# A change to a kernel

A Trainium2 kernel in Tile for eight cores. Each change is traced through the code before it is run; then its result is given, and at the end why.

## The inputs

From the reference program:

~~~python
kernel_name = 'mk_sandwich_d1_jaxref_r8_d90a60'
_drawn_inputs = setup_float32
def setup_float32(seed: int=0):
    np.random.seed(seed)
    _w = jnp.asarray
    def _L0_attn_setup():
        import jax, jax.numpy as jnp
        import numpy as np
        B, S, D = (2, 256, 128)
        H, P = (16, 64)
        NUM_OUT = 128
        key = jax.random.key(0)
        ks = jax.random.split(key, 9)
        sc = 0.05
        return {'x': jax.random.normal(ks[0], (B, S, D), jnp.float32), 'q_w': jax.random.normal(ks[1], (H, P, D), jnp.float32) * sc, 'q_b': jax.random.normal(ks[2], (H, 1, P), jnp.float32) * sc, 'k_w': jax.random.normal(ks[3], (H, P, D), jnp.float32) * sc, 'k_b': jax.random.normal(ks[4], (H, 1, P), jnp.float32) * sc, 'v_w': jax.random.normal(ks[5], (H, P, D), jnp.float32) * sc, 'v_b': jax.random.normal(ks[6], (H, 1, P), jnp.float32) * sc, 'l_w': jax.random.normal(ks[7], (NUM_OUT, P * H), jnp.float32) * sc, 'l_b': jax.random.normal(ks[8], (1, NUM_OUT), jnp.float32) * sc}
    _L0_attn_in = _L0_attn_setup()
    def _L0_ffn_setup():
        import jax, jax.numpy as jnp
        import numpy as np
        B, S, D, FF, E, L = (8, 256, 128, 512, 16, 4)
        def _unipool_layer(xt, router, W1, W2):
            logits = xt @ router
            probs = jax.nn.softmax(logits, axis=-1)
            w = jnp.max(probs, axis=-1)
            idx = jnp.argmax(probs, axis=-1)
            def body(acc, params):
                w1, w2, i = params
                h = jax.nn.silu(xt @ w1) @ w2
                sel = jnp.where(idx == i, w, 0.0)
                return (acc + sel[:, None] * h, None)
            out, _ = jax.lax.scan(body, jnp.zeros_like(xt), (W1, W2, jnp.arange(W1.shape[0])))
            return out
        key = jax.random.key(0)
        k0, k1, k2, k3 = jax.random.split(key, 4)
        x = jax.random.normal(k0, (B, S, D), dtype=jnp.float32)
        routers = jax.random.normal(k1, (L, D, E), dtype=jnp.float32) * 0.02
        W1 = jax.random.normal(k2, (E, D, FF), dtype=jnp.float32) * 0.02
        W2 = jax.random.normal(k3, (E, FF, D), dtype=jnp.float32) * 0.02
        return {'x': x, 'routers': routers, 'W1': W1, 'W2': W2}
    _L0_ffn_in = _L0_ffn_setup()
    _d = {'L0_attn_x': _L0_attn_in['x'], 'L0_attn_q_w': _L0_attn_in['q_w'], 'L0_attn_q_b': _L0_attn_in['q_b'], 'L0_attn_k_w': _L0_attn_in['k_w'], 'L0_attn_k_b': _L0_attn_in['k_b'], 'L0_attn_v_w': _L0_attn_in['v_w'], 'L0_attn_v_b': _L0_attn_in['v_b'], 'L0_attn_l_w': _L0_attn_in['l_w'], 'L0_attn_l_b': _L0_attn_in['l_b'], 'L0_ffn_routers': _L0_ffn_in['routers'], 'L0_ffn_W1': _L0_ffn_in['W1'], 'L0_ffn_W2': _L0_ffn_in['W2']}
    _x0 = _d['L0_attn_x']
    _d['L0_attn_x'] = jax.random.normal(jax.random.fold_in(jax.random.key(0), 1), (4, 512, 128), dtype=_x0.dtype)
    del _x0
    return _d
def setup_float32(seed=0):
    import zlib
    import numpy as np
    out = dict(_drawn_inputs(seed))
    spreads = {}
    factors = {'L0_attn_q_b': 8.0,
     'L0_attn_k_b': 3.369,
     'L0_ffn_routers': 8.0,
     'L0_ffn_W1': 8.0,
     'L0_ffn_W2': 8.0}
    for name, (base, spread) in spreads.items():
        noise = np.random.default_rng([zlib.crc32(name.encode()), seed]).standard_normal(out[name].shape)
        drawn = base * np.exp(spread * noise) if base else spread * noise
        out[name] = jnp.asarray(drawn.astype(out[name].dtype))
    for name, factor in factors.items():
        out[name] = (out[name] * factor).astype(out[name].dtype)
    return out
def setup_inputs():
    return {k: jnp.asarray(v).astype(jnp.bfloat16) for k, v in setup_float32(0).items()}
~~~

## The kernel

This version passes the check below. Parts that the changes do not touch are left out, as marked.

~~~python
from concourse import bass, mybir
from concourse.libnrt import (
    PhysicalAddress,
    get_dma_mask_from_physical,
    logical_to_physical_core_id,
)
from concourse.kernels.custom_comms.operand import DstId, remote_transfer
from concourse.masks import make_identity
F32 = mybir.dt.float32
F32R = mybir.dt.float32r
BF = mybir.dt.bfloat16
F16 = mybir.dt.float16
I32 = mybir.dt.int32
A = mybir.ActivationFunctionType
ALU = mybir.AluOpType
X = mybir.AxisListType.X
PSUM = bass.MemoryType.PSUM
def input_shard_spec():
    return {
        "L0_attn_x": (("core_a", "core_b"), None, None),
        "L0_attn_q_w": ("hbm", None, None),
        "L0_attn_k_w": ("hbm", None, None),
        "L0_attn_v_w": ("hbm", None, None),
        "L0_attn_q_b": ("hbm", None, None),
        "L0_attn_k_b": ("hbm", None, None),
        "L0_attn_v_b": ("hbm", None, None),
# ... lines 27 to 33 stand in the diff
    for i in range(n):
        nc.vector.bn_stats(out=st[:, i, :], in_=x[:, i, :])
    for i in range(n):
# ... lines 37 to 45 stand in the diff
    ps = arm.pa.phys
    free = get_dma_mask_from_physical(ps, pd) & ~taken
    mine = [e for e in range(16) if free >> e & 1][:n_engines]
    assert len(mine) == n_engines
    pa = PhysicalAddress.from_phys(pd)
    return [DstId(rid=pa.rid, pnc=pa.pnc)], sum(1 << e for e in mine)
def kernel(tc, ins, outs):
    nc = tc.nc
    x_in = ins["L0_attn_x"]
    out = outs[0]
    with tc.sbuf_pool(name="per", bufs=1) as per, tc.manual_schedule():
        xb = per.tile([128, 4, 128], BF, name="xb")
        nc.sync.dma_start(out=xb[:].rearrange("p (h j) d -> p h j d", h=2),
                          in_=x_in[:, :, :].rearrange("b (h p j) d -> p (b h) j d", h=2, p=128))
        wq = per.tile([128, 4, 128], BF, name="wq")
        wk = per.tile([128, 4, 128], BF, name="wk")
# ... lines 62 to 75 stand in the diff
        for i in range(4):
            e = slice(4 * i, 4 * i + 4)
            nc.sync.dma_start(out=W[:, e, 0:512], in_=ins["L0_ffn_W1"][e, :, :].rearrange("e d f -> d e f"))
            for c in range(4):
                nc.sync.dma_start(out=W[:, e, 512 + c * 128 : 640 + c * 128], in_=ins["L0_ffn_W2"][e, c * 128 : c * 128 + 128, :].rearrange("e p d -> p e d"))
        mhalf = per.tile([128, 4], F32, name="mhalf")
        nc.vector.memset(mhalf[:], -0.5)
        idf = per.tile([128, 128], F32, name="idf")
# ... lines 84 to 110 stand in the diff
            xh = at.tile([128, 512], BF, name="xh")
# ... lines 112 to 154 stand in the diff
                qh, ql, kh, kl = qks[p]
                kc = slice(kt * 128, kt * 128 + 128)
                ss = ps_s(), ps_s()
                for i, (kk, qq) in enumerate(((kh, qh), (kl, qh), (kh, ql))):
                    for s, lo in zip(ss, (0, 64)):
                        nc.tensor.matmul(s[:], kk[lo : lo + 64, kc], qq[lo : lo + 64, :], start=(i == 0), stop=(i == 2))
                nm = at.tile([128, 2], F32, name="nm", tag="nm", bufs=4)
                z = at.tile([128, 2], F32, name="z", tag="z", bufs=4)
                es = [at.tile([128, 512], F32R, name="e", tag="e", bufs=8) for _ in ss]
                for i, s in enumerate(ss):
                    nc.vector.tensor_reduce(out=nm[:, i : i + 1], in_=s[:], op=ALU.max, axis=X, negate=True)
                    nc.scalar.activation(out=es[i][:], in_=s[:], func=A.Exp, bias=nm[:, i : i + 1], accum_out=z[:, i : i + 1])
                st[g] = (z, es)
            def vscale(g):
                p, kt = divmod(g, 4)
# ... lines 170 to 227 stand in the diff
            for arm in tc.SwitchCoreId([mybir.EngineType.Pool], n=512):
                rank = arm.logical % 8
                h = rank & 1
# ... lines 231 to 238 stand in the diff
                    taken |= mask
                    tr.append(remote_transfer(dst_ids=ids, dma_engine_mask=mask, remote_sem=cc.sems[0].sem, src=src, dst=dst))
# ... lines 241 to 261 stand in the diff
            cc.remote_dma_broadcast_einops(every[:], yb[:].rearrange("p j d -> p (j d)"), remote_sem=cc.sems[0], repeat="R p f -> S p R f")
            cc.wait_inc(cc.sems[0], 16, acquire=[every[:]])
        ov = out[:, :, :].rearrange("b (h p j) d -> p (b h) (j d)", h=2, p=128)
        nc.sync.dma_start(out=ov[:, 0:4, :], in_=every[:, 0:4, :])
        nc.scalar.dma_start(out=ov[:, 4:8, :], in_=every[:, 4:8, :])
def moe_consts(tc, nc, per, idf):
    c = {}
    ones = per.tile([128, 128], BF, name="c_ones")
    nc.gpsimd.memset(ones[:], 1.0)
    su = per.tile([128, 128], BF, name="c_su")
    nc.gpsimd.memset(su[:], 1.0)
    nc.gpsimd.affine_select(out=su[:], in_=su[:], pattern=[[1, 128]], base=0, channel_multiplier=-1,
                            compare_op=ALU.is_gt, fill=0.0)
    m4 = per.tile([128, 128], BF, name="c_m4")
    nc.gpsimd.tensor_scalar(out=m4[:], in0=idf[:], scalar1=-4096.0, scalar2=None, op0=ALU.mult)
    idh = per.tile([128, 128], F16, name="c_idh")
    nc.gpsimd.tensor_copy(idh[:], idf[:])
    onesh = per.tile([128, 128], F16, name="c_onesh")
    nc.gpsimd.memset(onesh[:], 1.0)
    ti = per.tile([128, 512], I32, name="c_ti")
    ce = per.tile([1, 16], BF, name="c_ce")
    nc.gpsimd.iota(ti[0:1, 0:16], pattern=[[256, 16]], base=2048, channel_multiplier=0)
    nc.gpsimd.tensor_copy(ce[:], ti[0:1, 0:16])
    desc = per.tile([128, 16], F32, name="c_desc")
    nc.gpsimd.iota(ti[:, 0:16], pattern=[[-1, 16]], base=16, channel_multiplier=0)
    nc.gpsimd.tensor_copy(desc[:], ti[:, 0:16])
    krow = per.tile([128, 512], F16, name="c_krow")
    nc.gpsimd.iota(ti[:].rearrange("p (e i) -> p e i", i=C), pattern=[[256, 16], [1, C]], base=-2048, channel_multiplier=0)
    nc.gpsimd.tensor_copy(krow[:], ti[:])
    pi = per.tile([128, 2], I32, name="c_pi")
    nc.gpsimd.iota(pi[:, 0:1], pattern=[[0, 1]], base=0, channel_multiplier=1)
    nc.vector.tensor_scalar(out=pi[:, 1:2], in0=pi[:, 0:1], scalar1=31, scalar2=None, op0=ALU.bitwise_and)
    pf = per.tile([128, 3], F32, name="c_pf")
    nc.vector.tensor_copy(pf[:, 0:2], pi[:])
    nc.vector.tensor_tensor(out=pf[:, 2:3], in0=pf[:, 0:1], in1=pf[:, 1:2], op=ALU.subtract)
    kcol = per.tile([128, 4], F32, name="c_kcol")
    for g in range(4):
        nc.vector.scalar_tensor_tensor(out=kcol[:, g : g + 1], in0=pf[:, 2:3], scalar=8.0, in1=pf[:, 1:2], op0=ALU.mult, op1=ALU.add)
        nc.vector.tensor_scalar(out=kcol[:, g : g + 1], in0=kcol[:, g : g + 1], scalar1=1024.0 * g - 2048.0, scalar2=None, op0=ALU.add)
    o32 = per.tile([128, 128], BF, name="c_o32")
    nc.gpsimd.memset(o32[:], 1.0 / 32)
    cb = per.tile([1, 16], BF, name="c_cb")
    nc.gpsimd.memset(cb[:], -33.0 / 64)
    srow = per.tile([128, 8, 16], F32, name="c_srow")
    kaddr = per.tile([128, 8], F32, name="c_kaddr")
    irow = per.tile([128, 32], F32, name="c_irow")
    nc.gpsimd.iota(ti[:, 0:128].rearrange("p (s e) -> p s e", e=16), pattern=[[1, 8], [0, 16]], base=0, channel_multiplier=0)
    nc.gpsimd.tensor_copy(srow[:], ti[:, 0:128].rearrange("p (s e) -> p s e", e=16))
    nc.gpsimd.iota(ti[:, 0:8], pattern=[[32, 8]], base=32 - 2048, channel_multiplier=0)
    nc.gpsimd.tensor_copy(kaddr[:], ti[:, 0:8])
    nc.gpsimd.iota(ti[:, 0:32], pattern=[[1, 32]], base=0, channel_multiplier=0)
    nc.gpsimd.tensor_copy(irow[:], ti[:, 0:32])
    magic = per.tile([128, 16], F32, name="c_magic")
    nc.vector.memset(magic[:], 12582912.0)
    c.update(ones=ones, su=su, m4=m4, idh=idh, onesh=onesh, ce=ce, desc=desc, krow=krow, kcol=kcol, magic=magic, o32=o32, cb=cb, srow=srow, kaddr=kaddr, irow=irow)
    return c
def moe(tc, nc, xt, W, wr, idf, cst, xout, nlayers=4):
    with tc.sbuf_pool(name="moe", bufs=1) as mp, tc.tile_pool(name="mps", bufs=1, space=PSUM) as pp:
        def sb(shape, dt, name, bufs=2):
            return mp.tile(shape, dt, name=name, tag=name, bufs=bufs)
        def pz(shape=(128, 512)):
            return pp.tile(list(shape), F32, name="pz", tag="pz", bufs=3)
        def mm(out, lhsT, rhs, start, stop, **kw):
            nc.tensor.matmul(out, lhsT, rhs, start=start, stop=stop, skip_group_check=True, **kw)
        px = pp.tile([128, 256], F32, name="pXT", tag="pXT")
        for t in range(2):
            nc.tensor.transpose(px[:, t * 128 : t * 128 + 128], xt[:, t, :], idf[:])
        xTh = sb([128, 256], BF, "xTh")
        xTl = sb([128, 256], F16, "xTl")
        nc.scalar.copy(xTh[:], px[:, 0:256])
        nc.vector.tensor_tensor(out=xTl[:], in0=px[:, 0:256], in1=xTh[:], op=ALU.subtract)
        xkh = sb([128, 2, 128], BF, "xkh")
        xkl = sb([128, 2, 128], F16, "xkl")
        nc.scalar.copy(xkh[:], xt[:])
        nc.vector.tensor_tensor(out=xkl[:], in0=xt[:], in1=xkh[:], op=ALU.subtract)
        wprev = None
        pending = None
        for l in range(nlayers):
            pr = pp.tile([128, 512], F32, name="pR", tag="pR")
            pkb = pr[:, 256:512]
            pl = pr[:, 0:32].rearrange("p (t e) -> p t e", t=2)
            pk = pr[:, 32:64].rearrange("p (t e) -> p t e", t=2)
            pc = pr[:, 64:80]
            pkc = pr[:, 80:82]
            for t in range(2):
                c = slice(t * 128, t * 128 + 128)
# ... lines 348 to 352 left out
            for t in range(2):
                nc.vector.scalar_tensor_tensor(out=ew[:, t, :], in0=pl[:, t, :], scalar=mx[:, t : t + 1], in1=cst["desc"][:], op0=ALU.is_equal, op1=ALU.mult)
# ... lines 355 to 357 left out
            nc.vector.tensor_tensor(out=raw[:], in0=cst["desc"][:].unsqueeze(1).to_broadcast([128, 2, 16]),
                                    in1=m2[:].unsqueeze(2).to_broadcast([128, 2, 16]), op=ALU.is_equal)
            d = sb([128, 2, 16], F32, "d")
            nc.vector.tensor_tensor(out=d[:], in0=pl, in1=mx[:].unsqueeze(2).to_broadcast([128, 2, 16]), op=ALU.subtract)
            if pending is not None:
                pending()
            for t in range(2):
                mm(pk[:, t, :], cst["ones"][0:1, :], cst["ce"][:], t == 0, False)
            for t in range(2):
                mm(pk[:, t, :], cst["m4"][:], raw[:, t, :], False, False)
                if t:
                    mm(pk[:, t, :], cst["ones"][:], raw[:, 0, :], False, False)
                mm(pk[:, t, :], cst["su"][:], raw[:, t, :], False, True)
            mm(pc, cst["ones"][0:1, :], cst["cb"][:], True, False)
            for t in range(2):
                mm(pc, cst["o32"][:], raw[:, t, :], False, t == 1)
            key = sb([128, 2], F32, "key")
            nc.vector.tensor_reduce(out=key[:], in_=pk, op=ALU.min, axis=X)
            P = sb([128, 2, 768], BF, "P")
            for t in range(2):
                nc.vector.tensor_scalar(out=P[:, t, 0:512], in0=cst["krow"][:], scalar1=key[:, t : t + 1], scalar2=None, op0=ALU.is_equal)
            gh = pz()
            gl = pz()
            for (gg, src) in ((gh, xkh), (gl, xkl)):
                for t in range(2):
                    mm(gg[:], src[:, t, :], P[:, t, 0:512], t == 0, t == 1)
            xgh = sb([128, 768], BF, "xgh")
            xgl = sb([128, 768], F16, "xgl")
            nc.scalar.copy(xgh[:, 0:512], gh[:])
            nc.scalar.copy(xgl[:, 0:512], gl[:])
            cm = sb([128, 16], F32, "cm")
            nc.vector.tensor_scalar(out=cm[:], in0=pc, scalar1=-31.0 / 64, scalar2=12582912.0, op0=ALU.max, op1=ALU.add)
            ov = sb([128, 16], F32, "ov")
            nc.vector.tensor_tensor_scan(out=ov[:], data0=cm[:], data1=cst["magic"][:], initial=0.0, op0=ALU.add, op1=ALU.subtract)
            ovb = ov[:].unsqueeze(1).to_broadcast([128, 8, 16])
            le = sb([128, 8, 16], F32, "le")
            nc.vector.tensor_tensor(out=le[:], in0=ovb, in1=cst["srow"][:], op=ALU.is_le)
            es = sb([128, 8], F32, "es")
            nc.vector.tensor_reduce(out=es[:], in_=le[:], op=ALU.add, axis=X)
            off = sb([1, 8], I32, "off")
            nc.vector.tensor_scalar(out=off[:], in0=es[0:1, :], scalar1=15.0, scalar2=512.0, op0=ALU.min, op1=ALU.mult)
            dgk = sb([128, 2, 128], F16, "dgk")
            for t in range(2):
                nc.vector.tensor_scalar(out=dgk[:, t, :], in0=cst["idh"][:], scalar1=key[:, t : t + 1], scalar2=None, op0=ALU.mult)
            nc.vector.tensor_tensor(out=le[:], in0=ovb, in1=le[:], op=ALU.mult)
# ... lines 403 to 405 left out
            nc.vector.scalar_tensor_tensor(out=kc[:], in0=ox[:], scalar=-32.0, in1=cst["kaddr"][:], op0=ALU.mult, op1=ALU.add)
            nc.vector.scalar_tensor_tensor(out=kc[:], in0=es[:], scalar=256.0, in1=kc[:], op0=ALU.mult, op1=ALU.add)
            kro = sb([128, 8, 32], F16, "kro")
            nc.vector.tensor_tensor(out=kro[:], in0=kc[:].unsqueeze(2).to_broadcast([128, 8, 32]),
                                    in1=cst["irow"][:].unsqueeze(1).to_broadcast([128, 8, 32]), op=ALU.add)
# ... lines 411 to 413 left out
            _, offs = nc.values_load_multi_w_load_instructions(
                off[0:1, :], engines=[mybir.EngineType.Pool], min_val=0, max_val=15 * 512,
                skip_runtime_bounds_check_because="clamped to [0, 15*512] by the min above; a count of experts is not negative")
# ... lines 417 to 422 left out
            if wprev is not None:
                nc.gpsimd.tensor_tensor(out=d[:], in0=d[:], in1=wprev[:].unsqueeze(2).to_broadcast([128, 2, 16]), op=ALU.mult)
            def gate_a():
                nc.scalar.activation(out=th[:], in_=d[:], func=A.Tanh, scale=0.5)
                nc.gpsimd.tensor_scalar(out=dn[:], in0=th[:], scalar1=-1.0, scalar2=1.0, op0=ALU.mult, op1=ALU.add)
            def gate_b():
                nc.vector.reciprocal(dn[:], dn[:])
                nc.vector.scalar_tensor_tensor(out=dn[:], in0=th[:], scalar=1.0, in1=dn[:], op0=ALU.add, op1=ALU.mult)
                nc.vector.tensor_reduce(out=w[:], in_=dn[:], op=ALU.add, axis=X)
                nc.vector.reciprocal(w[:], w[:])
            S = sb([128, 6, 256], BF, "S")
            kb = sb([128, 256], F16, "kb")
            kcc = sb([128, 2], F32, "kcc")
            def sel_row():
                mm(pkb, cst["onesh"][:], dgk[:].rearrange("p g c -> p (g c)"), True, True)
                nc.scalar.copy(kb[:], pkb)
            def sel_col():
                for g in range(2):
                    mm(pkc[:, g : g + 1], kro[0:1, 4 * g : 4 * g + 4, :].rearrange("p s i -> p (s i)"), cst["onesh"][0:1, 0:1], True, True)
                nc.scalar.copy(kcc[:], pkc)
            def selector(g):
                kcl = cst["kcol"][:, g : g + 1] if g < 4 else kcc[:, g - 4 : g - 3]
                nc.vector.tensor_scalar(out=S[:, g, :], in0=kb[:], scalar1=kcl, scalar2=None, op0=ALU.is_equal)
# ... lines 446 to 448 left out
            def w1(g):
                z = pz()
                for s in range(4):
                    for c in range(4):
                        o = z[:, (s * 4 + c) * 32 : (s * 4 + c) * 32 + 32]
                        cols = slice(g * 128 + s * 32, g * 128 + s * 32 + 32)
                        lw = wts(g, s)[:, c * 128 : c * 128 + 128]
                        mm(o, lw, xgh[:, cols], s == 0 and c == 0, False)
                        mm(o, lw, xgl[:, cols], False, True)
                hf = sb([128, 512], F32, "hf", 3)
                hh = sb([128, 512], BF, "hh", 4)
                hl = sb([128, 512], F16, "hl", 4)
                nc.scalar.activation(out=hh[:], in_=z[:], func=A.Silu)
                nc.scalar.activation(out=hf[:], in_=z[:], func=A.Silu)
                nc.vector.tensor_tensor(out=hl[:], in0=hf[:], in1=hh[:], op=ALU.subtract)
                hs[g] = (hh, hl)
            yh = sb([128, 6, 128], BF, "yh")
            yl = sb([128, 6, 128], F16, "yl")
            def w2(g):
                y = pp.tile([128, 128], F32, name="y", tag="y", bufs=2)
# ... lines 469 to 473 left out
                nc.scalar.copy(yh[:, g, :], y[:])
                nc.vector.tensor_tensor(out=yl[:, g, :], in0=y[:], in1=yh[:, g, :], op=ALU.subtract)
            last = l == nlayers - 1
            pXT = pp.tile([128, 256], F32, name="pXT", tag="pXT")
            pXk = pp.tile([128, 256], F32, name="pXk", tag="pXk")
            def scatter(g):
# ... lines 480 to 482 left out
                for t in range(2):
                    c = slice(t * 128, t * 128 + 128)
# ... lines 485 to 487 left out
            def gather_ov():
                gv = pz()
                k = 0
                for (o, src) in ((0, xkh), (256, xkl)):
                    for t in range(2):
                        mm(gv[:, o : o + 256], src[:, t, :], P[:, t, 512:768], k == 0, t == 1)
                        k += 1
                nc.scalar.copy(xgh[:, 512:768], gv[:, 0:256])
# ... lines 496 to 525 left out
            if last:
                for t in range(2):
                    nc.vector.tensor_scalar(out=xout[:, t, :], in0=pXk[:, t * 128 : t * 128 + 128], scalar1=w[:, t : t + 1], scalar2=None, op0=ALU.mult)
            else:
                xTh = sb([128, 256], BF, "xTh")
                xTl = sb([128, 256], F16, "xTl")
                nc.scalar.copy(xTh[:], pXT[:])
                nc.vector.tensor_tensor(out=xTl[:], in0=pXT[:], in1=xTh[:], op=ALU.subtract)
                xkh = sb([128, 2, 128], BF, "xkh")
                xkl = sb([128, 2, 128], F16, "xkl")
                for t in range(2):
                    src = pXk[:, t * 128 : t * 128 + 128]
                    nc.scalar.activation(out=xkh[:, t, :], in_=src, func=A.Copy, scale=w[:, t : t + 1])
                def pending(pXk=pXk, xkl=xkl, xkh=xkh, w=w):
                    for t in range(2):
                        nc.vector.scalar_tensor_tensor(out=xkl[:, t, :], in0=pXk[:, t * 128 : t * 128 + 128], scalar=w[:, t : t + 1],
                                                       in1=xkh[:, t, :], op0=ALU.mult, op1=ALU.subtract)
                wprev = w
~~~

## The check

Each version is built for the chip and then run in the instruction-level simulator with its race detector on. The run must end, and the outputs must be finite and agree with the reference within bounds. A version can fail by a data race, a semaphore race, a deadlock, NaN or inf, wrong values, a read of memory that it has not written, or a refusal by the build. The simulator fills memory that was never written with NaN and refuses most reads of bytes that still belong to an earlier tile. Tile gives a tile its slot at its first write; tiles of one tag take their slots in the order in which the code first writes them, while other ready work may be reordered; a deadlock over slots is found when the kernel is built. The race detector takes semaphore waits and drains, with what follows from them, as order. Queue order serves between TensorE's matmuls and transposes, except in the row-tile case below; on another engine it does not order a compute instruction's write after an earlier compute instruction's read, whatever the distance. It also counts as data races, when nothing orders them, two engines on one PSUM bank and 32-partition quadrant, reads included; two matmuls from different row tiles of one tiling mode into one bank and quadrant; and two Pool instructions in which different Q7 cores both read or both write the same 16 partitions, the cores being counted from each operand's start partition. A wait on an engine's compute instruction covers its earlier compute instructions. Most reads of SBUF or PSUM bytes last written under another tensor's name are refused, padding included.

## Change 1, to the kernel above

~~~diff
--- before.py
+++ after.py
@@ -27,7 +27,7 @@
         "L0_attn_l_w": (None, "hbm"),
     }
 C = 32
-def layernorm(nc, pool, x, n, outs, mhalf, tag):
+def ln_stats(nc, pool, x, n, mhalf, tag, nmr=False):
     st = pool.tile([128, n, 6], F32, name=f"st{tag}")
     mv = pool.tile([128, n, 2], F32, name=f"mv{tag}")
     rs = pool.tile([128, n], F32, name=f"rs{tag}")
@@ -37,9 +37,14 @@
         nc.vector.bn_aggr(out=mv[:, i, :], in_=st[:, i, :])
     nc.vector.tensor_scalar(out=rs[:], in0=mv[:, :, 1], scalar1=1e-5, scalar2=None, op0=ALU.add)
     nc.gpsimd.tensor_tensor(out=rs[:], in0=rs[:], in1=mhalf[:, 0:n], op=ALU.pow)
-    for i in range(n):
-        nc.vector.tensor_scalar(out=outs(i), in0=x[:, i, :], scalar1=mv[:, i, 0:1], scalar2=rs[:, i : i + 1],
-                                op0=ALU.subtract, op1=ALU.mult)
+    nm = None
+    if nmr:
+        nm = pool.tile([128, n], F32, name=f"nm{tag}")
+        nc.vector.scalar_tensor_tensor(out=nm[:], in0=mv[:, :, 0], scalar=-1.0, in1=rs[:], op0=ALU.mult, op1=ALU.mult)
+    return mv, rs, nm
+def ln_apply(nc, out, x, mv, rs, i):
+    nc.vector.tensor_scalar(out=out, in0=x[:, i, :], scalar1=mv[:, i, 0:1], scalar2=rs[:, i : i + 1],
+                            op0=ALU.subtract, op1=ALU.mult)
 def transfers_to(arm, dst_rank, n_engines, taken):
     base = arm.logical - arm.logical % 8
     pd = logical_to_physical_core_id(base + dst_rank, arm.node_id_4 & 1, trn_type="TRN2")
@@ -62,14 +67,13 @@
         wv = per.tile([128, 4, 128], BF, name="wv")
         for eng, w, n in ((nc.scalar, wq, "q"), (nc.scalar, wk, "k"), (nc.sync, wv, "v")):
             eng.dma_start(out=w[:], in_=ins[f"L0_attn_{n}_w"][:, :, :].rearrange("h p d -> (h p) d").rearrange("(t p) d -> p t d", p=128))
-        kb4 = per.tile([4, 128], BF, name="kb4")
-        nc.gpsimd.dma_start(out=kb4[:], in_=ins["L0_attn_k_b"][:, :, :].rearrange("(t h) o p -> t (h o p)", h=2))
-        vb = per.tile([128, 512], BF, name="vb")
-        nc.gpsimd.dma_start(out=vb[:], in_=ins["L0_attn_v_b"][:, :, :].rearrange("h o p -> o (h p)").to_broadcast([128, 512]))
-        lb = per.tile([128, 128], BF, name="lb")
-        nc.gpsimd.dma_start(out=lb[:], in_=ins["L0_attn_l_b"][:, :].to_broadcast([128, 128]))
+        b8 = per.tile([8, 128], BF, name="b8")
+        nc.scalar.dma_start(out=b8[0:4, :], in_=ins["L0_attn_k_b"][:, :, :].rearrange("(t h) o p -> t (h o p)", h=2))
+        nc.scalar.dma_start(out=b8[4:8, :], in_=ins["L0_attn_v_b"][:, :, :].rearrange("(t h) o p -> t (h o p)", h=2))
         lw = per.tile([128, 512], BF, name="lw")
         nc.sync.dma_start(out=lw[:], in_=ins["L0_attn_l_w"][:, :])
+        lb = per.tile([128, 1], BF, name="lb")
+        nc.sync.dma_start(out=lb[:], in_=ins["L0_attn_l_b"][:, :].rearrange("o d -> d o"))
         wr = per.tile([128, 4, 16], BF, name="wr")
         nc.sync.dma_start(out=wr[:], in_=ins["L0_ffn_routers"][:, :, :].rearrange("l d e -> d l e"))
         W = per.tile([128, 16, 1024], BF, name="W")
@@ -84,27 +88,47 @@
         make_identity(nc, idf[:])
         idb = per.tile([128, 128], BF, name="idb")
         nc.vector.tensor_copy(idb[:], idf[:])
-        po = per.tile([128, 4, 128], F32, name="po")
+        cst = moe_consts(tc, nc, per, idf)
+        po = per.tile([128, 512], F32, name="po")
         with tc.sbuf_pool(name="att", bufs=1) as at, \
                 tc.tile_pool(name="ps", bufs=1, space=PSUM) as pp:
-            def ps_s(dt=F32):
+            def ps_s():
                 return pp.tile([128, 512], F32, name="s", tag="s", bufs=4)
-            def ps_c():
-                return pp.tile([128, 512], F32, name="c", tag="c", bufs=2)
-            pso = pp.tile([128, 4, 128], F32, name="pso", tag="o")
-            xn = at.tile([128, 4, 128], F32, name="xn")
-            layernorm(nc, at, xb[:], 4, lambda i: xn[:, i, :], mhalf, "a")
+            def ps_m(dt=F32):
+                return pp.tile([128, 512], dt, name="m", tag="m", bufs=3)
+            pso = pp.tile([128, 512], F32, name="pso", tag="o")
             wT = {}
-            for n, w in (("q", wq), ("k", wk), ("v", wv)):
-                pt = pp.tile([128, 512], BF, name="pt", tag="m")
+            for n, w in (("q", wq), ("k", wk)):
+                pt = ps_m(BF)
                 for t in range(4):
                     nc.tensor.transpose(pt[:, t * 128 : (t + 1) * 128], w[:, t, :], idb[:])
                 wT[n] = at.tile([128, 512], BF, name=f"wT{n}")
                 nc.scalar.copy(wT[n][:], pt[:])
-            ptk = pp.tile([128, 4], BF, name="ptk", tag="m")
-            nc.tensor.transpose(ptk[:], kb4[:], idb[0:4, 0:4])
-            kb = at.tile([128, 4], F32, name="kb")
-            nc.scalar.copy(kb[:], ptk[:])
+            ptb = pp.tile([128, 8], BF, name="ptb", tag="m", bufs=3)
+            nc.tensor.transpose(ptb[:], b8[:], idb[0:8, 0:8])
+            bT = at.tile([128, 8], F32, name="bT")
+            nc.scalar.copy(bT[:], ptb[:])
+            pt = pp.tile([128, 512], BF, name="lwp", tag="s", bufs=4)
+            for t in range(4):
+                nc.tensor.transpose(pt[:, t * 128 : (t + 1) * 128], lw[:, t * 128 : (t + 1) * 128], idb[:])
+            lwT = at.tile([128, 4, 128], BF, name="lwT")
+            nc.scalar.copy(lwT[:].rearrange("p t o -> p (t o)"), pt[:])
+            xn = at.tile([128, 4, 128], F32, name="xn")
+            mv, rs, nmr = ln_stats(nc, at, xb[:], 4, mhalf, "a", nmr=True)
+            for i in range(4):
+                if i % 2:
+                    nc.scalar.activation(out=xn[:, i, :], in_=xb[:, i, :], func=A.Identity, scale=rs[:, i : i + 1], bias=nmr[:, i : i + 1])
+                else:
+                    ln_apply(nc, xn[:, i, :], xb[:], mv, rs, i)
+            mh = at.tile([128, 1024], BF, name="mh")
+            ml = at.tile([128, 1024], F16, name="ml")
+            pms = [ps_m(), ps_m()]
+            for h in range(8):
+                lo = (h % 2) * 64
+                nc.tensor.matmul(pms[h % 2][:, (h // 2) * 128 : (h // 2) * 128 + 128], wv[lo : lo + 64, h // 2, :], lwT[lo : lo + 64, h // 2, :],
+                                 start=True, stop=True, skip_group_check=True)
+            bvr = at.tile([128, 4, 128], BF, name="bvr")
+            nc.vector.tensor_copy(bvr[:], bT[:, 4:8].unsqueeze(2).to_broadcast([128, 4, 128]))
             px = ps_s()
             for t in range(4):
                 nc.tensor.transpose(px[:, t * 128 : (t + 1) * 128], xn[:, t, :], idf[:])
@@ -112,43 +136,43 @@
             xl = at.tile([128, 512], F16, name="xl")
             nc.scalar.copy(xh[:], px[:])
             nc.vector.tensor_tensor(out=xl[:], in0=px[:], in1=xh[:], op=ALU.subtract)
-            def proj_a(p):
-                pq = pp.tile([128, 512], F32, name="pq", tag="m")
+            def proj(n, p):
+                pq = ps_m()
                 c = slice(p * 128, p * 128 + 128)
-                nc.tensor.matmul(pq[:], wT["q"][:, c], xh[:], start=True, stop=False)
-                nc.tensor.matmul(pq[:], wT["q"][:, c], xl[:], start=False, stop=True)
-                qh = at.tile([128, 512], BF, name="qh", tag="qh", bufs=2)
-                ql = at.tile([128, 512], F16, name="ql", tag="ql", bufs=2)
-                nc.scalar.activation(out=qh[:], in_=pq[:], func=A.Copy, scale=0.125)
-                nc.vector.scalar_tensor_tensor(out=ql[:], in0=pq[:], scalar=0.125, in1=qh[:], op0=ALU.mult, op1=ALU.subtract)
-                return qh, ql
-            def proj_b(p):
-                c = slice(p * 128, p * 128 + 128)
-                pk = pp.tile([128, 512], F32, name="pk", tag="m")
-                nc.tensor.matmul(pk[:], wT["k"][:, c], xh[:], start=True, stop=False)
-                nc.tensor.matmul(pk[:], wT["k"][:, c], xl[:], start=False, stop=True)
-                kh = at.tile([128, 512], BF, name="kh", tag="kh", bufs=2)
-                kl = at.tile([128, 512], F16, name="kl", tag="kl", bufs=2)
-                nc.scalar.activation(out=kh[:], in_=pk[:], func=A.Identity, bias=kb[:, p : p + 1])
-                nc.vector.scalar_tensor_tensor(out=kl[:], in0=pk[:], scalar=kb[:, p : p + 1], in1=kh[:], op0=ALU.add, op1=ALU.subtract)
-                return kh, kl
-            qks = {0: proj_a(0) + proj_b(0)}
-            v = at.tile([128, 4, 512], F32, name="v")
-            for t in range(4):
-                pv = ps_c() if t % 2 else ps_s()
-                c = slice(t * 128, t * 128 + 128)
-                nc.tensor.matmul(pv[:], xh[:, c], wT["v"][:], start=True, stop=False)
-                nc.tensor.matmul(pv[:], xl[:, c], wT["v"][:], start=False, stop=True)
-                nc.vector.tensor_tensor(out=v[:, t, :], in0=pv[:], in1=vb[:], op=ALU.add)
-            lw2 = at.tile([128, 8, 2, 64], BF, name="lw2")
-            for r in range(2):
-                nc.gpsimd.tensor_copy(lw2[:, :, r, :], lw[:].rearrange("p (h c) -> p h c", h=8))
-            lwT = at.tile([128, 8, 128], BF, name="lwT")
-            for g in range(2):
-                pt = pp.tile([128, 4, 128], BF, name="pt", tag="m")
-                for i in range(4):
-                    nc.tensor.transpose(pt[:, i, :], lw2[:, g * 4 + i, :, :].rearrange("p r c -> p (r c)"), idb[:])
-                nc.scalar.copy(lwT[:, g * 4 : g * 4 + 4, :], pt[:])
+                nc.tensor.matmul(pq[:], wT[n][:, c], xh[:], start=True, stop=False)
+                nc.tensor.matmul(pq[:], wT[n][:, c], xl[:], start=False, stop=True)
+                hi = at.tile([128, 512], BF, name=n + "h", tag=n + "h", bufs=2)
+                lo = at.tile([128, 512], F16, name=n + "l", tag=n + "l", bufs=2)
+                if n == "q":
+                    nc.scalar.activation(out=hi[:], in_=pq[:], func=A.Copy, scale=0.125)
+                    nc.vector.scalar_tensor_tensor(out=lo[:], in0=pq[:], scalar=0.125, in1=hi[:], op0=ALU.mult, op1=ALU.subtract)
+                else:
+                    nc.scalar.activation(out=hi[:], in_=pq[:], func=A.Identity, bias=bT[:, p : p + 1])
+                    nc.vector.scalar_tensor_tensor(out=lo[:], in0=pq[:], scalar=bT[:, p : p + 1], in1=hi[:], op0=ALU.add, op1=ALU.subtract)
+                return hi, lo
+            qks = {0: proj("q", 0) + proj("k", 0)}
+            for j in range(2):
+                mhv, mlv = (m[:].rearrange("d (p j o) -> d p j o", p=4, j=2)[:, :, j, :] for m in (mh, ml))
+                pmv = pms[j][:].rearrange("d (p o) -> d p o", p=4)
+                nc.scalar.copy(mhv, pmv)
+                nc.vector.tensor_tensor(out=mlv, in0=pmv, in1=mhv, op=ALU.subtract)
+            bias = at.tile([128, 8, 128], F32, name="bias")
+            for j in range(2):
+                pb = ps_m()
+                for p in range(4):
+                    nc.tensor.matmul(pb[:, p * 128 : p * 128 + 128], bvr[64 * j : 64 * j + 64, p, :], lwT[64 * j : 64 * j + 64, p, :],
+                                     start=True, stop=True, skip_group_check=True)
+                nc.scalar.copy(bias[:].rearrange("k (p j) o -> k p j o", j=2)[:, :, j, :], pb[:].rearrange("k (p o) -> k p o", p=4))
+            v = at.tile([128, 4, 8, 128], F32, name="v")
+            def values(kt, j):
+                pv = ps_m()
+                c = slice(j * 512, j * 512 + 512)
+                k = slice(kt * 128, kt * 128 + 128)
+                nc.tensor.matmul(pv[:], xh[:, k], mh[:, c], start=True, stop=False)
+                nc.tensor.matmul(pv[:], xl[:, k], mh[:, c], start=False, stop=False)
+                nc.tensor.matmul(pv[:], xh[:, k], ml[:, c], start=False, stop=True)
+                nc.vector.tensor_tensor(out=v[:, kt, 4 * j : 4 * j + 4, :].rearrange("p h o -> p (h o)"), in0=pv[:],
+                                        in1=bias[:, 4 * j : 4 * j + 4, :].rearrange("p h o -> p (h o)"), op=ALU.add)
             st = {}
             def scores(g):
                 p, kt = divmod(g, 4)
@@ -170,58 +194,32 @@
                 z, es = st[g]
                 rz = at.tile([128, 2], F32, name="rz", tag="rz", bufs=4)
                 nc.vector.reciprocal(rz[:], z[:])
-                vf = at.tile([128, 2, 64], F32, name="vf", tag="vf", bufs=3)
-                vs = at.tile([128, 2, 2, 64], F32R, name="vs", tag="vs", bufs=3)
-                nc.gpsimd.tensor_tensor(out=vf[:], in0=v[:, kt, p * 128 : p * 128 + 128].rearrange("p (a b) -> p a b", a=2),
-                                        in1=rz[:].unsqueeze(2).to_broadcast([128, 2, 64]), op=ALU.mult)
-                nc.gpsimd.tensor_copy(vs[:, :, 0, :], vf[:])
-                nc.gpsimd.tensor_tensor(out=vs[:, :, 1, :], in0=vf[:], in1=vs[:, :, 0, :].bitcast(F32), op=ALU.subtract)
+                vs = at.tile([128, 2, 128], F32R, name="vs", tag="vs", bufs=4)
+                nc.gpsimd.tensor_tensor(out=vs[:], in0=v[:, kt, 2 * p : 2 * p + 2, :],
+                                        in1=rz[:].unsqueeze(2).to_broadcast([128, 2, 128]), op=ALU.mult)
                 st[g] = (vs, es)
-            cs = {}
-            def ctx(g):
-                p, kt = divmod(g, 4)
+            def attend(g):
                 vs, es = st.pop(g)
-                if kt == 0:
-                    cs[p] = (ps_c(), ps_c())
                 for i in range(2):
-                    nc.tensor.matmul(cs[p][i][:], vs[:, i, :, :].rearrange("p r c -> p (r c)"), es[i][:], start=(kt == 0), stop=(kt == 3))
-            ch, cl = {}, {}
-            def ctx_hi(p):
-                for i in range(2):
-                    ch[2 * p + i] = at.tile([128, 512], BF, name="ch", tag="ch", bufs=4)
-                    nc.scalar.copy(ch[2 * p + i][:], cs[p][i][:])
-            def ctx_lo(p):
-                for i in range(2):
-                    cl[2 * p + i] = at.tile([128, 512], F16, name="cl", tag="cl", bufs=4)
-                    nc.vector.tensor_tensor(out=cl[2 * p + i][:], in0=cs[p][i][:], in1=ch[2 * p + i][:], op=ALU.subtract)
-            def oproj(h):
-                for src in (ch[h], cl[h]):
-                    for t in range(4):
-                        nc.tensor.matmul(pso[:, t, :], src[:, t * 128 : t * 128 + 128], lwT[:, h, :],
-                                         start=(h == 0 and t == 0 and src is ch[h]), stop=(h == 7 and src is cl[h]),
-                                         skip_group_check=True)
-            for g in range(19):
+                    nc.tensor.matmul(pso[:], vs[:, i, :], es[i][:], start=(g == 0 and i == 0), stop=(g == 15 and i == 1))
+            nxt = {}
+            for g in range(18):
                 p, kt = divmod(g, 4)
                 if g < 16:
                     scores(g)
+                if g < 8:
+                    values(g % 4, g // 4)
                 if 1 <= g < 17:
                     vscale(g - 1)
-                if g >= 6 and (g - 6) % 4 < 2:
-                    oproj(2 * ((g - 6) // 4) + (g - 6) % 4)
-                if 2 <= g < 18:
-                    ctx(g - 2)
-                    if (g - 2) % 4 == 3:
-                        ctx_hi((g - 2) // 4)
-                        ctx_lo((g - 2) // 4)
-                if p < 3 and kt == 2:
-                    qa = proj_a(p + 1)
-                if p < 3 and kt == 3:
-                    qks[p + 1] = qa + proj_b(p + 1)
-            oproj(7)
-            nc.scalar.copy(po[:, 0:2, :], pso[:, 0:2, :])
-            nc.vector.tensor_copy(po[:, 2:4, :], pso[:, 2:4, :])
-        ra = per.tile([128, 2, 128], F32, name="ra")
-        rb = per.tile([128, 2, 128], F32, name="rb")
+                if 2 <= g:
+                    attend(g - 2)
+                if p < 3 and kt == 0:
+                    nxt["q"] = proj("q", p + 1)
+                if p < 3 and kt == 1:
+                    qks[p + 1] = nxt["q"] + proj("k", p + 1)
+            nc.scalar.copy(po[:], pso[:])
+        ra = per.tile([128, 256], F32, name="ra")
+        rb = per.tile([128, 256], F32, name="rb")
         xr = per.tile([128, 2, 128], BF, name="xr")
         with tc.collective(replica_groups=[list(range(8))], shared_outs=[ra[:], rb[:], xr[:]], sems=2) as cc:
             passed = cc.remote_sem_update_broadcast(cc.sems[1]).ins
@@ -231,8 +229,8 @@
                 taken = 0
                 tr = []
                 for (dst_rank, n, src, dst) in (
-                    (rank ^ 1, 8, po[:, 2 * (1 - h) : 2 * (1 - h) + 2, :], ra[:]),
-                    (rank, 5, po[:, 2 * h : 2 * h + 2, :], rb[:]),
+                    (rank ^ 1, 8, po[:, 256 * (1 - h) : 256 * (1 - h) + 256], ra[:]),
+                    (rank, 5, po[:, 256 * h : 256 * h + 256], rb[:]),
                     (rank, 3, xb[:, 2 * h : 2 * h + 2, :], xr[:]),
                 ):
                     ids, mask = transfers_to(arm, dst_rank, n, taken)
@@ -241,21 +239,29 @@
                 cc.remote_dma_fused(tr)
             cc.wait_inc(cc.sems[0], 16, acquire=[ra[:], rb[:]])
             cc.wait_inc(cc.sems[1], passed.remote_sem_inc(), acquire=[xr[:]])
-        att = per.tile([128, 2, 128], F32, name="att_o")
-        nc.vector.tensor_tensor(out=att[:], in0=ra[:], in1=rb[:], op=ALU.add)
-        nc.vector.tensor_tensor(out=att[:], in0=att[:], in1=lb[:].unsqueeze(1).to_broadcast([128, 2, 128]), op=ALU.add)
         x1 = per.tile([128, 2, 128], F32, name="x1")
-        layernorm(nc, per, att[:], 2, lambda i: x1[:, i, :], mhalf, "b")
-        nc.vector.tensor_tensor(out=x1[:], in0=x1[:], in1=xr[:], op=ALU.add)
-        xt = per.tile([128, 2, 128], F32, name="xt0", tag="xt", bufs=2)
-        layernorm(nc, per, x1[:], 2, lambda i: xt[:, i, :], mhalf, "c")
-        cst = moe_consts(tc, nc, per, idf)
+        xt = per.tile([128, 2, 128], F32, name="xt0")
+        with tc.tile_pool(name="px", bufs=1, space=PSUM) as pp:
+            oT = per.tile([128, 256], F32, name="oT")
+            nc.vector.scalar_tensor_tensor(out=oT[:], in0=ra[:], scalar=lb[:], in1=rb[:], op0=ALU.add, op1=ALU.add)
+            att = pp.tile([128, 2, 128], F32, name="att")
+            for t in range(2):
+                nc.tensor.transpose(att[:, t, :], oT[:, t * 128 : t * 128 + 128], idf[:])
+            mv, rs, _ = ln_stats(nc, per, att[:], 2, mhalf, "b")
+            for i in range(2):
+                ln_apply(nc, x1[:, i, :], att[:], mv, rs, i)
+            nc.vector.tensor_tensor(out=x1[:], in0=x1[:], in1=xr[:], op=ALU.add)
+            mv, rs, _ = ln_stats(nc, per, x1[:], 2, mhalf, "c")
+            for i in range(2):
+                ln_apply(nc, xt[:, i, :], x1[:], mv, rs, i)
         xo = per.tile([128, 2, 128], F32, name="xo")
         moe(tc, nc, xt, W, wr, idf, cst, xo)
         xt = xo
         y = per.tile([128, 2, 128], F32, name="y")
         yb = per.tile([128, 2, 128], BF, name="yb")
-        layernorm(nc, per, xt[:], 2, lambda i: y[:, i, :], mhalf, "d")
+        mv, rs, _ = ln_stats(nc, per, xt[:], 2, mhalf, "d")
+        for i in range(2):
+            ln_apply(nc, y[:, i, :], xt[:], mv, rs, i)
         nc.vector.tensor_tensor(out=yb[:], in0=x1[:], in1=y[:], op=ALU.add)
         every = per.tile([128, 8, 256], BF, name="every")
         with tc.collective(replica_groups=[list(range(8))], shared_outs=[every[:]], sems=1) as cc:
~~~

### Trace

**1. Hunks in order.**
- `layernorm` is split into `ln_stats` (new `nm{tag}` tile, [128,n] F32) and `ln_apply`.
- Loads: `kb4`, `vb` and the broadcast `lb` go. `b8` [8,128] BF (two ACT DMAs) and `lb` [128,1] BF (SP) arrive.
- `moe_consts` moves before the attention. `po` becomes [128,512].
- PSUM tags: `s` 4, `m` 3, `o` 1; tag `c` goes.
- New or reshaped SBUF tiles: `bT`, `lwT`, `mh`, `ml`, `bvr`, `bias`, `v` [128,4,8,128]. `proj` merges the two projections.
- The context and output projections merge into `attend`, which accumulates in `pso` [o, q].
- Transfers slice `po` by 256 columns.
- After the collective: `oT`, a PSUM pool `px` with `att`, and three norms.

**2. Shapes of the loads.** `("hbm", None, None)` leaves 8 heads per core, as the old `kb4` [4,128] confirms. Rows 0–3 of `b8` hold k biases and rows 4–7 v biases, and both DMAs cover every byte. The transpose with `idb[0:8, 0:8]` gives `ptb` [128,8] BF: an even count, unit step, so the pairwise 2-byte writes fall in place. Column 4+t of `bT` holds the v bias of heads 2t and 2t+1, on partitions 0–63 and 64–127.

**3. PSUM room.** The three tags need 4+3+1 = 8 banks, exactly the 8 that exist. `lwp` is a 1 KiB tile under tag `s`; `ptb` is small under `m`. Pool `px` opens after `ps` has closed, and `mps` after `px`.

**4. Algebra of the fold.** Row 64h+c of `wv` is at partition 64(h%2)+c, slab h//2. `lw` column block t transposes to `lwT[:, t, :]` with the same partition rule. So `wv[lo : lo + 64, h // 2, :]` against `lwT[lo : lo + 64, h // 2, :]` gives the [d, o] product for head h. For h=5: lo=64, slab 2, `pms[1]` columns 256–383. The copy to `mh` at [p=2, j=1] lands at columns 5·128, which is head 5. `bias` uses the same (p j) order, and every row k of `pb` gets the head's sum over c because `bvr` repeats over k. The softmax reduces along queries, so `rz` is per key and scales rows of `v`; `pso[o, q]` sums over heads and keys. The fold is linear and holds.

**5. Do different row tiles meet in one bank?** lo=0 matmuls go only to `pms[0]`, lo=64 only to `pms[1]`; `pb` for j=0 and j=1 are separate tiles. Scores keep `ss` in two banks. Should a slot be reused across row tiles, the ACT or DVE reader of the first tile stands between them, and Tile waits for it. Repeated `start=True` in one bank clears bits, not data (the Trainium skill's PSUM page), and each product is a single matmul on its own columns, so nothing is lost.

**6. Does tag `m` deadlock?** First writes run: q weights, k weights, `ptb`, `pms[0]`, `pms[1]`, q projection, k projection, `pb`, `pb`. The two `pms` tiles are live until `nc.scalar.copy(mhv, pmv)` and the `ml` subtraction, both written after `qks = {0: ...}`. The third slot goes to the q projection. The k projection needs a slot while `pms` still holds two. The q projection's readers, `hi` and `lo`, precede it in code, so its slot is back in the free pool. A strict rotation would hand it a `pms` slot and block, but slots come from the free pool, not by turn. After the `mh`/`ml` loop both `pms` slots return, so `pb` and `values` find room. No cycle appears.

**7. Main loop by hand.**
- g=0: `scores(0)`, `values(0, 0)` writes `v[:, 0, 0:4]`, then q for p=1.
- g=1: `values(1, 0)`, `vscale(0)` reads `v[:, 0, 0:2]`, already written; then k for p=1.
- g=2: `attend(0)` opens `pso` with start.
- g=7: `values(3, 1)` finishes heads 4–7 of the last key tile. `vscale(8)`, at g=9, is the first to read head 4.
- g=8: q for p=3 reuses p=1's slot, last read by `scores(7)`.
- g=17: `attend(15)`, stop on i=1.

`es` lives three trips, 6 tiles of 8. `vs`, `z` and `rz` have four each for shorter lives. `qks[p + 1]` is made at kt=1, before its first use at the next kt=0.

**8. Accumulation in `pso`.** 32 matmuls, all K=128, M=128, N=512 over the same bank; only g=0,i=0 starts. No other tile uses tag `o`. `nc.scalar.copy(po[:], pso[:])` waits for the last one.

**9. Same-bank readers.** `hi` (ACT) precedes `lo` (DVE), which reads `hi`; `mhv` precedes `mlv` likewise; `nm` precedes Exp. `pb` is read by ACT alone, `att` by DVE alone. No unordered ACT/DVE pair on one bank appears.

**10. Operands.** `lb` is a BF pointer scalar on VectorE, legal at its own dtype by the Trainium skill's VectorE page. Its load moves two bytes per partition, slow but contiguous per partition. In `oT`, all inputs start at partition 0. `ln_stats` and `ln_apply` on `att` have one PSUM tensor input. `nmr` = −mean·rs, so Identity with `scale=rs`, `bias=nmr` equals the subtract-multiply. GpSimd writes `vs` from two SBUF inputs, no PSUM. Both `attend` operands are produced as F32R.

**11. Numbers.** Dropping the residual half of `vs` leaves it rounded to F32R, like `es`, which had no residual before either; error grows by a factor near √2 if the roundings are alike. The fold drops only xl·ml, near 2⁻¹⁸ relative. A near-tie in a router could flip a token, yet the larger error source was already present. The bounds are not printed, so this remains an exposure.

**12. After the collective.** Query column t·128+p is token slab t, so `256 * h` matches `xb[:, 2 * h : 2 * h + 2, :]`. `oT` transposes per slab to [p, o], the layout of `xr`. `lb` is added once. The semaphore waits on `ra`, `rb` and `xr` stand unchanged.

**13. The moved constants.** `moe_consts` reads only `idf`, written by `make_identity` above the call. Its Pool operands start at partition 0, so each core keeps its own partitions; reuse of `ti` is tracked by Tile. In space, `v` takes 16 KiB, `es` 16 and `W` 32, so the total stays far below 208 KiB.

**14. Weighing.** No certain fault was found. The riskiest new access is the k projection's slot while `pms` holds two of three. It is closed by `hi` and `lo` of the q projection standing before it in code. The coarser `vs` is the remaining doubt, as wrong values. The forecast is a pass.

Verdict before the run: it passes the check (chance of passing: 79 in 100).

### Result

The version passed the check.

## Why change 1 passed

A near version failed with a data race:

~~~text
concourse.bass_interp.WorkerRaceCondition: Worker process crashed during simulation: 1 (exit code 1), 2 (exit code 1), 3 (exit code 1), 4 (exit code 1), 5 (exit code 1), 6 (exit code 1), 7 (exit code 1), 8 (exit code 1)
[cut]
~~~

From that version to this one:

~~~diff
--- before.py
+++ after.py
@@ -126,5 +126,5 @@
             for h in range(8):
                 lo = (h % 2) * 64
-                nc.tensor.matmul(pms[h // 4][:, (h % 4) * 128 : (h % 4) * 128 + 128], wv[lo : lo + 64, h // 2, :], lwT[lo : lo + 64, h // 2, :],
+                nc.tensor.matmul(pms[h % 2][:, (h // 2) * 128 : (h // 2) * 128 + 128], wv[lo : lo + 64, h // 2, :], lwT[lo : lo + 64, h // 2, :],
                                  start=True, stop=True, skip_group_check=True)
             bvr = at.tile([128, 4, 128], BF, name="bvr")
@@ -153,15 +153,15 @@
             qks = {0: proj("q", 0) + proj("k", 0)}
             for j in range(2):
-                c = slice(j * 512, j * 512 + 512)
-                nc.scalar.copy(mh[:, c], pms[j][:])
-                nc.vector.tensor_tensor(out=ml[:, c], in0=pms[j][:], in1=mh[:, c], op=ALU.subtract)
+                mhv, mlv = (m[:].rearrange("d (p j o) -> d p j o", p=4, j=2)[:, :, j, :] for m in (mh, ml))
+                pmv = pms[j][:].rearrange("d (p o) -> d p o", p=4)
+                nc.scalar.copy(mhv, pmv)
+                nc.vector.tensor_tensor(out=mlv, in0=pmv, in1=mhv, op=ALU.subtract)
             bias = at.tile([128, 8, 128], F32, name="bias")
-            def vbias(j):
+            for j in range(2):
                 pb = ps_m()
-                for h in range(4 * j, 4 * j + 4):
-                    lo = (h % 2) * 64
-                    nc.tensor.matmul(pb[:, (h % 4) * 128 : (h % 4) * 128 + 128], bvr[lo : lo + 64, h // 2, :], lwT[lo : lo + 64, h // 2, :],
+                for p in range(4):
+                    nc.tensor.matmul(pb[:, p * 128 : p * 128 + 128], bvr[64 * j : 64 * j + 64, p, :], lwT[64 * j : 64 * j + 64, p, :],
                                      start=True, stop=True, skip_group_check=True)
-                nc.scalar.copy(bias[:, 4 * j : 4 * j + 4, :].rearrange("p h o -> p (h o)"), pb[:])
+                nc.scalar.copy(bias[:].rearrange("k (p j) o -> k p j o", j=2)[:, :, j, :], pb[:].rearrange("k (p o) -> k p o", p=4))
             v = at.tile([128, 4, 8, 128], F32, name="v")
             def values(kt, j):
@@ -208,8 +208,4 @@
                 if g < 16:
                     scores(g)
-                if g == 0:
-                    vbias(0)
-                if g == 4:
-                    vbias(1)
                 if g < 8:
                     values(g % 4, g // 4)
~~~

The riskiest place is the set of K=64 matmuls. Their operands start at partition 0 or 64, so they run as two different row tiles of one tiling mode. The check counts two such matmuls into one PSUM bank and 32-partition quadrant, when nothing orders them, as a data race, and the Trainium skill's PSUM page says that the chip raises a collision there. Queue order does not serve across row tiles of one tiling mode in one bank and quadrant.

In this version `pms[h % 2]` takes `lo = (h % 2) * 64`, so each one-bank tile receives a single row tile. `bvr[64 * j : 64 * j + 64, p, :]` gives each `pb` one j in the same way. The strided `mhv` and `mlv` views put the heads back in order.

The near version wrote `pms[h // 4]`. Heads 0 to 3 alternated lo = 0, 64, 0, 64 in one bank, on all 128 output partitions, with nothing between them. `vbias` did the same in `pb`. The near version is reported as a data race; its printed message, a `WorkerRaceCondition` in eight workers, names no pair. Both places make the same fault; which of them was reported is not printed, and the matmuls into `pms` come first in the code. The near version also placed `vbias` inside the loop, but those bias reads follow their writes under Tile's tracking.

The trace in hindsight. The forecast was right. Step 5 decided it: "lo=0 matmuls go only to `pms[0]`, lo=64 only to `pms[1]`; `pb` for j=0 and j=1 are separate tiles". Step 14 names another place, the `m` slots, as the riskiest.

Step 7 is right that "`vscale(8)`, at g=9, is the first to read head 4". `vscale(8)` has p=2, kt=0 and reads heads 4 and 5 of key tile 0, which `values(0, 1)` wrote at g=4; the order holds.

Step 6 rests on free-pool slots, and it is right about a strict rotation of three: the q projection would take the slot of `ptb`, and the k projection that of `pms[0]`, whose readers come later in code.

The run settles step 11's doubt about the bounds for these inputs.

To carry over. When a change adds matmuls with K=64 at start partitions 0 and 64, list for each PSUM bank which row tile writes it. Two row tiles of one tiling mode in one bank and quadrant, with no wait or explicit drain between them, are a race even on the one TensorE queue.
